# A change to a kernel

A Trainium2 kernel in raw Bass. Each change is traced through the code before it is run; then its result is given, and at the end why.

## The inputs

The reference program's inputs, by name, type and shape:

~~~text
L0_attn_x: float32 [8, 512, 128]
L0_attn_Wq: float32 [128, 128]
L0_attn_Wk: float32 [128, 128]
L0_attn_Wv: float32 [128, 128]
L0_attn_Wo: float32 [128, 128]
L0_attn_wA: float32 [128, 32]
L0_attn_wB: float32 [32, 128]
L0_attn_conv_w: float32 [128, 3]
L0_attn_beta_w: float32 [128, 16]
L0_attn_g_w: float32 [128, 16]
L0_attn_g_b: float32 [16]
L0_attn_qnorm_w: float32 [8]
L0_attn_knorm_w: float32 [8]
L0_ffn_keys: float32 [16, 128]
L0_ffn_w1: float32 [16, 512, 128]
L0_ffn_b1: float32 [16, 512]
L0_ffn_w2: float32 [16, 128, 512]
L0_ffn_b2: float32 [16, 128]
L0_ffn_rw: float32 [16, 128]
L0_ffn_rb: float32 [16]
L0_c: float32 [8, 128]
L0_wmod: float32 [128, 768]
L1_attn_W_in: float32 [128, 288]
L1_attn_w_conv: float32 [4, 1, 288]
L1_attn_b_conv: float32 [288]
L1_attn_theta: float32 [1, 1, 32, 4, 4]
L1_attn_decay_slopes: float32 [28]
L1_attn_anchor_slopes: float32 [4]
L1_attn_score_scale: float32 [32]
L1_attn_deriv_logits: float32 [3]
L1_attn_norm_scale: float32 [32]
L1_attn_W_re: float32 [16, 4]
L1_attn_W_im: float32 [16, 4]
L1_attn_W_out: float32 [128, 128]
L1_ffn_W_fc: float32 [512, 128]
L1_ffn_W_proj: float32 [128, 512]
L1_c: float32 [8, 128]
L1_wmod: float32 [128, 768]
~~~

## The kernel

This version passes the check below. Parts that the changes do not touch are left out, as marked.

~~~python
import numpy as np
import concourse.bass as bass
from concourse import mybir
from contextlib import ExitStack
F32, BF16 = mybir.dt.float32, mybir.dt.bfloat16
ACT, ALU, AX = mybir.ActivationFunctionType, mybir.AluOpType, mybir.AxisListType
B, T, D = 8, 512, 128
NT = T // 128
H, DH = 16, 8
G4 = 4
C = 16
NC = T // C
E, TOPK, F = 16, 4, 512
NF = F // 128
KH, HD, M = 32, 4, 4
# ... lines 16 to 28 left out
NCONST = const_columns()
# ... lines 30 to 61 left out
class Event:
    def __init__(self, sem, times=1):
        self.sem, self.times = sem, times
    def __call__(self, k=None):
        return self.sem, self.times if k is None else k + 1
def once(nc, name, times=1):
    return Event(nc.alloc_semaphore(name), times)
def semaphore_ranges(sems):
    runs = []
    for n in sorted(s.num for s in sems):
        if runs and runs[-1][-1] + 1 == n:
            runs[-1].append(n)
        else:
# ... lines 75 to 81 stand in the diff
    w = {}
    for k in names:
        shape = list(dram["s_" + k].shape)
        w[k] = ctx.enter_context(nc.sbuf_tensor("s_" + k, shape, F32))[tuple(slice(None) for _ in shape)]
    return w
def load_small(nc, dram, w, label):
    loaded = nc.alloc_semaphore(label + "_small")
    with nc.Block() as block:
        @block.sync
        def _(sp):
            for k in w:
                sp.dma_start(w[k], dram["s_" + k]).then_inc(loaded, 16)
            sp.wait_ge(loaded, 16 * len(w))
PHASES = "ABC"
def layer0_attention(nc, ps, xs, cst, wts, mods, gates, bounce):
    ctx = ExitStack()
    with ctx:
        def sb(name, shape, dt=F32):
            return ctx.enter_context(nc.sbuf_tensor("a_" + name, shape, dt))
        made = []
        def ev(name, n=1):
            made.append(ctx.enter_context(nc.semaphore("a_" + name)))
            return Event(made[-1], n)
# ... lines 105 to 111 left out
        stats, mv = sb("stats", [128, NT, 6]), sb("mv", [128, NT, 2])
        lnv, rstd = sb("lnv", [128, NT]), sb("rstd", [128, NT])
# ... lines 114 to 116 left out
        xn, hT, uA = front[:, 0:T].rearrange("p (t f) -> p t f", t=NT), front[:, T:2 * T], front[0:32, 2 * T:3 * T]
# ... lines 118 to 125 left out
        whole = sb("whole", [128, 4, T])
# ... lines 127 to 165 left out
        own, total = (yU[:, 64 * i:64 * i + 64].rearrange("p (t h) -> p t h", h=H) for i in range(2))
# ... lines 167 to 174 left out
        NJ = len(JOBS)
# ... lines 176 to 179 left out
        TBANK = [2, 3, 4, 7]
        ENDS = [2 * (i + 1) * (i + 2) - 1 for i in range(NT)]
        setup, setup_pool, go = once(nc, "a_setup", 5), once(nc, "a_setup_pool", 4), once(nc, "a_go")
        started, over = ev("started", 4), ev("over", 4)
        e_stats, e_mv, e_lnv, e_rstd, e_xn = ev("stats", NT), ev("mv", NT), ev("lnv"), ev("rstd"), ev("xn", NT)
        e_xT, e_hT, e_proj, e_uA = ev("xT"), ev("hT"), ev("proj", 7), ev("uA")
        e_sq, e_sum, e_log, e_inv = ev("sq", 3), ev("sum", 3), ev("log", 3), ev("inv", 3)
# ... lines 187 to 209 left out
        e_x, e_exp, e_pv = ev("x", NJ), ev("exp", NJ), ev("pv", NJ)
        e_rep, e_mulv, e_oi = ev("rep", C), ev("mulv", C), ev("oi", C)
        e_own, e_osum, e_onT, e_oT, e_raw = ev("own"), ev("osum", NT), ev("onT"), ev("oT"), ev("raw", NT)
        e_tail, e_y, e_out = ev("tail", 2 * NT + 1), ev("y"), ev("out")
        within = semaphore_ranges(made)
# ... lines 215 to 411 left out
            nc.vector.tensor_copy(identb[:, :], con("ident"))
# ... lines 413 to 658 left out
        def _(pe):
# ... lines 660 to 662 left out
            with pe.Fori(0, B) as b:
# ... lines 664 to 667 left out
                    last = nc.tensor.transpose(ps[:, 0, 128 * t:128 * t + 128], xn[:, t, :], con("ident"))
# ... lines 669 to 723 left out
                    last = nc.tensor.transpose(ps[:, 5, 128 * t:128 * t + 128], bw[:, 128 * t:128 * t + 128], con("ident"))
# ... lines 725 to 727 left out
                    last = nc.tensor.transpose(ps[:, 6, 128 * t:128 * t + 128], X2[:, 1, 128 * t:128 * t + 128], con("ident"))
# ... lines 729 to 731 left out
                    last = nc.tensor.transpose(ps[:, 7, 128 * t:128 * t + 128], vf[:, 128 * t:128 * t + 128], con("ident"))
# ... lines 733 to 849 left out
                def scores(n):
                    i, g, j = JOBS[n]
                    if n >= 3:
                        pe.wait_ge(*e_exp(n - 3))
# ... lines 854 to 870 left out
                def values(n):
                    i, g, j = JOBS[n]
                    pe.wait_ge(*e_exp(n))
                    if i >= 2 and g == 0 and j == i:
                        pe.wait_ge(*e_raw(i - 2))
                    for r in range(4):
                        v0 = (DH + 1) * (H * j + 4 * g + r)
                        last = mm(ps[32 * r:32 * r + 32, i % 2, 128 * g:128 * g + 128], vflat[:, v0:v0 + 32],
                                  Pt[:, n % 3, 128 * r:128 * r + 128], start=j == i, stop=j == 0,
                                  skip_group_check=True)
# ... lines 881 to 897 left out
                for i in range(NT):
                    mm(ps[:, TBANK[i], :].rearrange("p (h c) -> p h c", c=32)[:, :, 0:DH],
                       oi[:, 128 * i:128 * i + 128], con("ident"), start=False, stop=True,
                       skip_group_check=True).then_inc(e_osum.sem, 1)
                pe.wait_ge(*e_mulv())
                for t in range(NT):
                    pe.wait_ge(*e_tail(NT + 1 + t))
                    last = nc.tensor.transpose(ps[:, 5, 128 * t:128 * t + 128], on[:, 128 * t:128 * t + 128], con("ident"))
                last.then_inc(e_onT.sem, 1)
                pe.wait_ge(*e_oT())
                for t in range(NT):
                    last = mm(ps[:, 6, 128 * t:128 * t + 128], oT[:, 128 * t:128 * t + 128], wts["wo"], start=True,
                              stop=True, skip_group_check=True)
                last.then_inc(e_y.sem, 1)
# ... lines 912 to 1123 stand in the diff
        for k in range(KH):
            out[k, :, :, k, :] = wt.reshape(HD, M, HD)
        return out.reshape(128, M, 128)
    ns = v["L1_attn_norm_scale"].reshape(2, HD, M)
    tap = v["L1_attn_w_conv"][:, 0, :].T
    bc = v["L1_attn_b_conv"].reshape(-1, 1)
    t = np.arange(T, dtype=np.float32)[None, :]
    anchors = v["L1_attn_anchor_slopes"].shape[0]
    pos = np.where(np.arange(KH)[:, None] < KH - anchors, T - 1 - t, t).astype(np.float32)
    return {"s_win": v["L1_attn_W_in"], "s_wbd": np.stack([bd(v["L1_attn_W_re"]), bd(v["L1_attn_W_im"])], 1),
            "s_ns": np.tile(ns.transpose(1, 0, 2).reshape(HD, 2 * M), (KH, 1)),
# ... lines 1135 to 1139 left out
            "s_deriv": np.tile(v["L1_attn_deriv_logits"].reshape(1, 3), (128, 1)),
            "s_wout": v["L1_attn_W_out"], "s_fc": v["L1_ffn_W_fc"].T,
            "s_proj": v["L1_ffn_W_proj"].T.reshape(NF, 128, D).transpose(1, 0, 2)}
MAGIC = 1.5 * 2.0 ** 23
TURN = 6.283185
STEPS, DECAY, THRESHOLD = 5, 0.9, 1.0
def layer1(nc, dram, ps, xs, cst, mods, gates):
    ctx = ExitStack()
    with ctx:
        made = []
        wts = places(nc, ctx, dram, LAYER1_WEIGHTS)
        load_small(nc, dram, wts, "c")
        def sb(name, shape, dt=F32):
            return ctx.enter_context(nc.sbuf_tensor("c_" + name, shape, dt))
        def ev(name, n=1):
            made.append(ctx.enter_context(nc.semaphore("c_" + name)))
            return Event(made[-1], n)
# ... lines 1157 to 1159 left out
        stats, mv = sb("stats", [128, 2, NT, 6]), sb("mv", [128, 2, NT, 2])
        lnv, rstd, xn = sb("lnv", [128, 2, NT]), sb("rstd", [128, 2, NT]), sb("xn", [128, 2, NT, D])
        hT = sb("hT", [128, 2, T])
        val, gate, score = sb("val", [128, T]), sb("gate", [128, T]), sb("score", [KH, T])
# ... lines 1164 to 1168 left out
        ones, den, inv, ms = sb("ones", [128, T]), sb("den", [128, T]), sb("inv", [128, T]), sb("ms", [128, T])
        yT, ya = sb("yT", [128, T]), sb("ya", [128, T])
        rel, hid = sb("rel", [128, 2, T]), sb("hid", [128, NF, T])
        y, mem, spk, cnt = sb("y", [128, T]), sb("mem", [128, T]), sb("spk", [128, T]), sb("cnt", [128, T])
        setup, go = once(nc, "c_setup", 2), once(nc, "c_go")
        s_der, s_soft, s_th, s_time = once(nc, "c_der", 5), once(nc, "c_soft", 5), once(nc, "c_th", 2), once(nc, "c_time")
        started, over = ev("started", 4), ev("over", 4)
        e_stats, e_mv, e_lnv, e_rstd, e_xn = ev("stats", 2 * NT), ev("mv", 2 * NT), ev("lnv", 2), ev("rstd", 2), ev("xn", 2 * NT)
        e_xT, e_hT, e_z = ev("xT", 2), ev("hT", 2), ev("z", 3)
# ... lines 1178 to 1180 left out
        e_turn, e_round, e_frac, e_abs, e_sin = ev("turn", M), ev("round", M), ev("frac", M), ev("abs", M), ev("sin", 2 * M)
        e_prod, e_num, e_nsq, e_sum, e_mix = ev("prod", 2 * M), ev("num", 2 * M), ev("nsq", 2 * M), ev("sum", 2 * M), ev("mix")
        e_ms, e_rsq, e_y, e_o, e_oc, e_x = ev("ms", 2), ev("rsq", 2), ev("y", 3), ev("o"), ev("oc"), ev("x")
        e_h, e_rel, e_hid, e_f, e_fc = ev("h", NF), ev("rel", NF), ev("hid", NF), ev("f"), ev("fc")
        e_lif = ev("lif", 2 + 4 * (STEPS - 1) + 1)
        within = semaphore_ranges(made)
        block = ctx.enter_context(nc.Block())
        @block.sync
        def _(sp):
            with sp.Fori(0, B) as b:
                sp.sem_inc(go.sem, 1)
                sp.wait_ge(*started())
                sp.wait_ge(*over())
                for numbers in within:
                    sp.sem_clear(numbers)
        @block.gpsimd
        def _(po):
            nc.gpsimd.memset(ones[:, :], 1.0).then_inc(setup.sem, 1)
            with po.Fori(0, B) as b:
                po.wait_ge(go.sem, b + 1)
                po.sem_inc(started.sem, 1)
                po.sem_inc(over.sem, 1)
# ... lines 1203 to 1212 left out
            nc.scalar.activation(timew[:, :], wts["pos"], ACT.Exp, scale=sp0[:, 3:4]).then_inc(s_time.sem, 1)
# ... lines 1214 to 1406 left out
                        last = nc.tensor.transpose(ps[:, 0, 128 * t:128 * t + 128], xn[:, i, t, :], con("ident"))
# ... lines 1408 to 1440 left out
def prologue(nc, dram, ps, xs, cst, w, mods, gates):
    ctx = ExitStack()
    with ctx:
        def ev(name, n=1):
            return once(nc, "p_" + name, n)
# ... lines 1446 to 1448 left out
        wide = ctx.enter_context(nc.sbuf_tensor("p_wide", [128, 2 * B, 128], F32))
        raw = ctx.enter_context(nc.sbuf_tensor("p_raw", [128, 4, B, D], F32))
        e_load, e_exp, e_silu, e_wide, e_mod, e_modc = ev("load", 16), ev("exp"), ev("silu", 3), ev("wide"), ev("mod"), ev("modc")
        e_gate, e_gatec, e_sign = ev("gate", 8), ev("gatec", 8), ev("sign", 4)
# ... lines 1453 to 1455 left out
        def _(sp):
            sp.dma_start(ct[:, :, :], dram["ct"]).then_inc(e_load.sem, 16)
            sp.dma_start(wmod[:, :, :], dram["wmod"]).then_inc(e_load.sem, 16)
            sp.dma_start(cst[:, :], dram["const"]).then_inc(e_load.sem, 16)
            for k in small:
                sp.dma_start(w[k[2:]], dram[k]).then_inc(e_load.sem, 16)
            sp.dma_start(xs[:, :, :], dram["x"].rearrange("b (t p) d -> p (b t) d", p=128)).then_inc(e_load.sem, 16)
        total = 16 * (4 + len(small))
        @block.scalar
        def _(act):
            act.wait_ge(e_load.sem, total)
            nc.scalar.activation(et[:, :, :], ct[:, :, :], ACT.Exp, scale=-1.0).then_inc(e_exp.sem, 1)
        @block.vector
        def _(ve):
            ve.wait_ge(*e_exp())
            nc.vector.tensor_scalar(et[:, :, :], et[:, :, :], 1.0, None, ALU.add).then_inc(e_silu.sem, 1)
            ve.wait_ge(*e_silu(0))
            nc.vector.reciprocal(et[:, :, :], et[:, :, :]).then_inc(e_silu.sem, 1)
# ... lines 1474 to 1476 left out
            nc.vector.tensor_copy(wide[:, :, :], ct[:, :, :].rearrange("p l b -> p (l b)").unsqueeze(2)
                                  .broadcast_to([128, 2 * B, 128])).then_inc(e_wide.sem, 1)
# ... lines 1479 to 1485 left out
            for j in range(8):
                ve.wait_ge(*e_gate(j))
                nc.vector.tensor_copy(raw[:, j // 2, 4 * (j % 2):4 * (j % 2) + 4, :],
                                      ps[:, j, :].rearrange("p (b d) -> p b d", d=D)).then_inc(e_gatec.sem, 1)
            ve.wait_ge(*e_gatec())
            nc.vector.tensor_scalar(gates[:, :, :, :], raw[:, :, :, :], 0.0, 2.0, ALU.is_ge, ALU.mult).then_inc(e_sign.sem, 1)
# ... lines 1492 to 1495 left out
            nc.vector.tensor_scalar(raw[:, :, :, :], raw[:, :, :, :], 0.25, None, ALU.max).then_inc(e_sign.sem, 1)
# ... lines 1497 to 1503 left out
        def _(pe):
            pe.wait_ge(*e_silu())
            pe.wait_ge(e_load.sem, total)
            for l in range(2):
                for j in range(6):
                    o = (6 * l + j) * B
                    last = nc.tensor.matmul(ps[:, 0, o:o + B], wmod[:, l, 128 * j:128 * j + 128], ct[:, l, :],
                                            start=True, stop=True, skip_group_check=True)
            last.then_inc(e_mod.sem, 1)
            pe.wait_ge(*e_wide())
            pe.wait_ge(*e_modc())
            for j in range(8):
                l, which = j // 4, j // 2 % 2
                col = (2, 5)[which] * D
                for c in range(4):
# ... lines 1519 to 1525 stand in the diff
        xs = ctx.enter_context(nc.sbuf_tensor("xs", [128, B * NT, D], F32))
        cst = ctx.enter_context(nc.sbuf_tensor("cst", [128, NCONST], F32))
        mods = ctx.enter_context(nc.sbuf_tensor("mods", [128, 4, 2, B], F32))
        gates = ctx.enter_context(nc.sbuf_tensor("gates", [128, 4, B, D], F32))
        with ExitStack() as ctx_a:
            w = places(nc, ctx_a, dram, ATTENTION_WEIGHTS)
            prologue(nc, dram, ps, xs, cst, w, mods, gates)
# ... lines 1533 to 1539 stand in the diff
        block = ctx.enter_context(nc.Block())
        @block.sync
        def _(sp):
            sp.dma_start(out.rearrange("b (t p) d -> p (b t) d", p=128), xs[:, :, :]).then_inc(stored, 16)
            sp.wait_ge(stored, 16)
def layouts(v):
    c = np.ascontiguousarray
    def col(a):
        return c(np.asarray(a, np.float32).reshape(-1, 1))
# ... lines 1549 to 1561 left out
    return {k: c(a) for k, a in out.items()}
def kernel(**inputs):
    import concourse.bacc as bacc
    from concourse.bass_utils import run_bass_kernel_spmd
    nc = bacc.Bacc("TRN2", target_bir_lowering=False, num_devices=1)
    arrays = layouts({k: np.asarray(a) for k, a in inputs.items()})
    dram = {k: nc.dram_tensor("in_" + k, a.shape, mybir.dt.from_np(a.dtype), kind="ExternalInput").ap()
            for k, a in arrays.items()}
    out = nc.dram_tensor("out_0", (B, T, D), F32, kind="ExternalOutput").ap()
# ... lines 1571 to 1576 stand in the diff
~~~

## The check

Each version is built for the chip and then run in the instruction-level simulator with its race detector on. The run must end, and the outputs must be finite and agree with the reference within bounds. A version can fail by a data race, a semaphore race, a deadlock, NaN or inf, wrong values, a read of memory that it has not written, or a refusal by the build. The simulator fills memory that was never written with NaN and refuses most reads of bytes that still belong to an earlier tile.

## Change 1, to the kernel above

~~~diff
--- before.py
+++ after.py
@@ -75,7 +75,7 @@
             runs.append([n])
     return [range(r[0], r[-1] + 1) for r in runs]
 ATTENTION_WEIGHTS = ("wq", "wk", "wv", "wo", "wA", "wB", "conv", "beta", "g", "g_b", "qn", "kn")
-EXPERT_WEIGHTS = ("b1", "b2", "keys", "rw", "rb")
+EXPERT_WEIGHTS = ("b2", "keys", "rw", "rb", "route")
 LAYER1_WEIGHTS = ("win", "wbd", "ns", "tapv", "tapg", "taps", "bcv", "bcg", "bcs", "theta", "pos", "slope", "sscale",
                   "deriv", "wout", "fc", "proj")
 def places(nc, ctx, dram, names):
@@ -912,212 +912,385 @@
                 pe.wait_ge(*e_y())
                 pe.sem_inc(over.sem, 1)
 def layouts_experts(v):
-    return {"w1": v["L0_ffn_w1"].transpose(2, 0, 1),
-            "w2": v["L0_ffn_w2"].transpose(2, 0, 1).reshape(NF, 128, E, D).transpose(1, 2, 0, 3),
-            "s_b1": v["L0_ffn_b1"].reshape(E, NF, 128).transpose(2, 0, 1).reshape(128, E * NF),
+    w1 = v["L0_ffn_w1"].transpose(2, 0, 1)
+    w2 = v["L0_ffn_w2"].transpose(2, 0, 1).reshape(NF, 128, E, D).transpose(1, 2, 0, 3).reshape(128, E, NF * D)
+    b1 = v["L0_ffn_b1"].reshape(E, NF, 128).transpose(2, 0, 1)
+    return {"wexp": np.concatenate([w1, w2, b1], 2),
             "s_b2": v["L0_ffn_b2"], "s_keys": v["L0_ffn_keys"].T, "s_rw": v["L0_ffn_rw"].T,
-            "s_rb": v["L0_ffn_rb"].reshape(1, E)}
-def layer0_experts(nc, dram, ps, xs, cst, mods, gates):
+            "s_rb": v["L0_ffn_rb"].reshape(1, E), "s_route": route_constants()}
+PAGE = 128
+PAGES = B * T * TOPK // PAGE + E
+WE = F + NF * D + NF
+AT_B1 = F + NF * D
+def route_constants():
+    p = np.arange(128)[:, None]
+    n = np.arange(B * NT)
+    below = p < np.arange(128)[None, :]
+    fresh = np.broadcast_to(np.tile(n > 0, E)[None, :], (128, E * B * NT))
+    before = np.broadcast_to((TOPK * n)[None, :], (128, B * NT))
+    number = np.broadcast_to(np.arange(PAGES)[None, :], (128, PAGES))
+    return np.concatenate([below, fresh, before, number], 1).astype(np.float32)
+def layer0_experts(nc, dram, ps, xs, cst, mods, gates, hrows, yrows):
     ctx = ExitStack()
     with ctx:
-        made = []
         wts = places(nc, ctx, dram, EXPERT_WEIGHTS)
         load_small(nc, dram, wts, "b")
         def sb(name, shape, dt=F32):
             return ctx.enter_context(nc.sbuf_tensor("b_" + name, shape, dt))
         def ev(name, n=1):
-            made.append(ctx.enter_context(nc.semaphore("b_" + name)))
-            return Event(made[-1], n)
+            return Event(ctx.enter_context(nc.semaphore("b_" + name)), n)
+        NTT = B * NT
+        I32 = mybir.dt.int32
         ident = cst[:, CONST["ident"][0]:CONST["ident"][1]]
-        w1, w2 = sb("w1", [128, E, F]), sb("w2", [128, E, NF, D])
+        route = wts["route"]
+        below, fresh = route[:, 0:128], route[:, 128:128 + E * NTT]
+        before, number = route[:, 128 + E * NTT:128 + E * NTT + NTT], route[:, 128 + E * NTT + NTT:]
+        we, stage = sb("w", [128, E, WE]), sb("stage", [128, 2, WE])
         kr, ksq, ones = sb("kr", [128, E]), sb("ksq", [128, E]), sb("ones", [128, 128])
         minus, krow = sb("minus", [128, E]), sb("krow", [1, E])
-        stats, mv = sb("stats", [128, NT, 6]), sb("mv", [128, NT, 2])
-        lnv, rstd, xn = sb("lnv", [128, NT]), sb("rstd", [128, NT]), sb("xn", [128, NT, D])
-        hT, hsq = sb("hT", [128, T]), sb("hsq", [128, T])
-        logit, left = sb("logit", [128, NT, E + TOPK]), sb("left", [128, NT, E + TOPK])
-        top, shifted, chosen = sb("top", [128, NT, 8]), sb("shifted", [128, NT, E]), sb("chosen", [128, NT, E])
-        raw, total, share = sb("raw", [128, NT, E]), sb("total", [128, NT]), sb("share", [128, NT, E])
-        shareT, acc, ya = sb("shareT", [E, T]), sb("acc", [128, NT, D]), sb("ya", [128, NT, D])
-        hid = sb("hid", [128, 2 * NF, T])
-        HB = [2, 3, 4, 5]
-        setup, go, setup_row = once(nc, "b_setup", 6), once(nc, "b_go"), once(nc, "b_row")
-        loaded = [once(nc, f"b_loaded{e}", 32) for e in range(E)]
-        started, over = ev("started", 4), ev("over", 4)
-        e_stats, e_mv, e_lnv, e_rstd, e_xn = ev("stats", NT), ev("mv", NT), ev("lnv"), ev("rstd"), ev("xn", NT)
-        e_xT, e_hT, e_hsq, e_log, e_logc = ev("xT"), ev("hT"), ev("hsq"), ev("log"), ev("logc")
-        e_top, e_left, e_shift, e_chosen, e_exp = ev("top", NT), ev("left", NT), ev("shift"), ev("chosen"), ev("exp")
-        e_share, e_shareT, e_shareTc, e_b2 = ev("share", 4), ev("shareT"), ev("shareTc"), ev("b2")
-        e_hid, e_gelu, e_out, e_acc = ev("hid", E * NF), ev("gelu", E * NF), ev("out", E), ev("acc", 1 + E * NT)
-        e_end = ev("end")
-        within = semaphore_ranges(made)
+        stats, mv = sb("stats", [128, NTT, 6]), sb("mv", [128, NTT, 2])
+        lnv, rstd, xn = sb("lnv", [128, NTT]), sb("rstd", [128, NTT]), sb("xn", [128, 2, NT, D])
+        hT, hsq = sb("hT", [128, 2, T]), sb("hsq", [128, 2, T])
+        htok = sb("htok", [128, NTT, D])
+        logit, left = sb("logit", [128, 2, NT, E + TOPK]), sb("left", [128, 2, NT, E + TOPK])
+        top, shifted = sb("top", [128, 2, NT, 8]), sb("shifted", [128, 2, NT, E])
+        raw, total = sb("raw", [128, 2, NT, E]), sb("total", [128, 2, NT])
+        chosen, share = sb("chosen", [128, NTT, E]), sb("share", [128, NTT, E])
+        cum, pos = sb("cum", [128, E, NTT]), sb("pos", [128, E, NTT])
+        seq, rank, sel = sb("seq", [128, NTT, E]), sb("rank", [128, NTT, E]), sb("sel", [128, 2, NTT, E])
+        slot_f, slot = sb("slot_f", [128, TOPK, NTT]), sb("slot", [128, TOPK, NTT], I32)
+        share4 = sb("share4", [128, TOPK, NTT])
+        need, pages, base, end = sb("need", [128, E]), sb("pages", [128, E]), sb("base", [128, E]), sb("end", [128, E])
+        past, owner_f, owner = sb("past", [1, PAGES, E]), sb("owner_f", [1, PAGES]), sb("owner", [1, PAGES], I32)
+        DEEP = 6
+        hrow, hTp = sb("hrow", [128, DEEP, D]), sb("hTp", [128, 2, PAGE])
+        hid, orow = sb("hid", [128, 2, NF, PAGE]), sb("orow", [128, DEEP, D])
+        shareT = sb("shareT", [E, 2, T])
+        got = we[:, :, :].rearrange("p e c -> p (e c)")[:, 0:2 * NT * TOPK * D]\
+            .rearrange("p (i t k d) -> p i t k d", i=2, t=NT, k=TOPK)
+        acc, ya = sb("acc", [128, 2, NT, D]), sb("ya", [128, 2, NT, D])
+        setup, setup_row = ev("setup", 6), ev("row", 2)
+        e_loaded = ev("loaded", 16 * E)
+        e_stats, e_mv, e_lnv, e_rstd, e_xn = ev("stats", NTT), ev("mv", NTT), ev("lnv"), ev("rstd"), ev("xn", NTT)
+        e_xT, e_hT, e_hsq, e_log, e_logc = ev("xT", B), ev("hT", B), ev("hsq", B), ev("log", B), ev("logc", B)
+        e_back, e_htok = ev("back", B), ev("htok", B)
+        e_top, e_left, e_shift, e_chosen, e_exp = ev("top", NTT), ev("left", NTT), ev("shift", B), ev("chosen", B), ev("exp", B)
+        e_share = ev("share", 4 * B)
+        e_count, e_seq, e_cum, e_need, e_pos, e_rank = ev("count", 2), ev("seq"), ev("cum", 2), ev("need", 4), ev("pos", 2), ev("rank", 2)
+        e_sel, e_slotf, e_slot = ev("sel", 2 * TOPK), ev("slotf", TOPK), ev("slot", TOPK)
+        e_share4, e_past, e_owner = ev("share4", TOPK), ev("past", 3), ev("owner")
+        e_sent = ev("sent", 16 * TOPK * NTT)
+        e_hrow = [ev(f"hrow{i}") for i in range(DEEP)]
+        e_kept = [ev(f"kept{i}") for i in range(DEEP)]
+        e_turn, e_turned, e_stage = ev("turn", PAGES), ev("turned", PAGES), ev("stage", PAGES)
+        e_hid, e_gelu, e_out, e_row = ev("hid", PAGES), ev("gelu", PAGES), ev("out", PAGES), ev("orow", PAGES)
+        e_got = [ev(f"got{i}") for i in range(2)]
+        e_shareT, e_shareTc, e_b2 = ev("shareT", B), ev("shareTc", B), ev("b2", B)
+        BATCH = NT * TOPK
+        e_acc, e_gate, e_end = ev("acc", B * BATCH), ev("gate", B), ev("end", B)
         block = ctx.enter_context(nc.Block())
         @block.sync
         def _(sp):
             for e in range(E):
-                sp.dma_start(w1[:, e, :], dram["w1"][:, e, :]).then_inc(loaded[e].sem, 16)
-                sp.dma_start(w2[:, e, :, :], dram["w2"][:, e, :, :]).then_inc(loaded[e].sem, 16)
-            sp.wait_ge(*setup_row())
-            with sp.Fori(0, B) as b:
-                sp.sem_inc(go.sem, 1)
-                sp.wait_ge(*started())
-                sp.wait_ge(*over())
-                for numbers in within:
-                    sp.sem_clear(numbers)
+                sp.dma_start(we[:, e, :], dram["wexp"][:, e, :]).then_inc(e_loaded.sem, 16)
+            sp.wait_ge(*e_sent())
+            for p in range(PAGES + DEEP + 2):
+                if p < PAGES:
+                    if p >= DEEP:
+                        sp.wait_ge(*e_turn(p - DEEP))
+                    sp.dma_start(hrow[:, p % DEEP, :], hrows[PAGE * p:PAGE * p + PAGE, :])\
+                        .then_inc(e_hrow[p % DEEP].sem, 16)
+                q = p - DEEP - 2
+                if q >= 0:
+                    sp.wait_ge(*e_row(q))
+                    sp.dma_start(yrows[PAGE * q:PAGE * q + PAGE, :], orow[:, q % DEEP, :])\
+                        .then_inc(e_kept[q % DEEP].sem, 16)
         @block.gpsimd
         def _(po):
             nc.gpsimd.memset(ones[:, :], 1.0).then_inc(setup.sem, 1)
             nc.gpsimd.memset(minus[:, :], -1.0).then_inc(setup.sem, 1)
-            with po.Fori(0, B) as b:
-                po.wait_ge(go.sem, b + 1)
-                po.sem_inc(started.sem, 1)
-                po.sem_inc(over.sem, 1)
+            po.wait_ge(*e_htok())
+            for k in range(TOPK):
+                po.wait_ge(*e_slot(k))
+                for n in range(NTT):
+                    nc.gpsimd.indirect_dma_start(hrows, bass.IndirectOffsetOnAxis(slot[:, k, n:n + 1], 0), htok[:, n, :],
+                                                 None).then_inc(e_sent.sem, 16)
+            po.wait_ge(*e_owner())
+            po.wait_ge(*e_loaded())
+            for p in range(PAGES):
+                e = po.value_load(owner[0:1, p:p + 1], min_val=0, max_val=E - 1)
+                if p >= 2:
+                    po.wait_ge(*e_out(p - 2))
+                nc.gpsimd.tensor_copy(stage[:, p % 2, :], we[:, bass.ds(e, 1), :]).then_inc(e_stage.sem, 1)
+            for i in range(DEEP):
+                po.wait_ge(e_kept[i].sem, 16 * len(range(i, PAGES, DEEP)))
+            for b in range(B):
+                if b >= 2:
+                    po.wait_ge(*e_acc((b - 1) * BATCH - 1))
+                for t in range(NT):
+                    for k in range(TOPK):
+                        n = b * NT + t
+                        nc.gpsimd.indirect_dma_start(got[:, b % 2, t, k, :], None, yrows,
+                                                     bass.IndirectOffsetOnAxis(slot[:, k, n:n + 1], 0))\
+                            .then_inc(e_got[b % 2].sem, 16)
         @block.scalar
         def _(act):
             nc.scalar.activation(ksq[:, :], wts["keys"], ACT.Square).then_inc(setup.sem, 1)
-            with act.Fori(0, B) as b:
-                act.wait_ge(go.sem, b + 1)
-                act.sem_inc(started.sem, 1)
-                act.wait_ge(*e_mv())
-                nc.scalar.activation(lnv[:, :], mv[:, :, 1], ACT.Ln, bias=1e-5).then_inc(e_lnv.sem, 1)
-                act.wait_ge(*e_lnv())
-                nc.scalar.activation(rstd[:, :], lnv[:, :], ACT.Exp, scale=-0.5).then_inc(e_rstd.sem, 1)
-                act.wait_ge(*e_xT())
-                nc.scalar.activation(hT[:, :], ps[:, 0, :], ACT.Identity, bias=mods[:, 1, 1, bass.ds(b, 1)],
-                                     scale=mods[:, 1, 0, bass.ds(b, 1)]).then_inc(e_hT.sem, 1)
-                act.wait_ge(*e_hT())
-                nc.scalar.activation(hsq[:, :], hT[:, :], ACT.Square).then_inc(e_hsq.sem, 1)
-                act.wait_ge(*e_shift())
-                nc.scalar.activation(raw[:, :, :], shifted[:, :, :], ACT.Exp).then_inc(e_exp.sem, 1)
-                for e in range(E):
-                    for f in range(NF):
-                        n = e * NF + f
-                        act.wait_ge(*e_hid(n))
-                        if e >= 2:
-                            act.wait_ge(*e_out(e - 2))
-                        nc.scalar.activation(hid[:, n % (2 * NF), :], ps[:, HB[f], :], ACT.Gelu,
-                                             bias=wts["b1"][:, n:n + 1]).then_inc(e_gelu.sem, 1)
-                act.sem_inc(over.sem, 1)
+            act.wait_ge(*e_mv())
+            nc.scalar.activation(lnv[:, :], mv[:, :, 1], ACT.Ln, bias=1e-5).then_inc(e_lnv.sem, 1)
+            act.wait_ge(*e_lnv())
+            nc.scalar.activation(rstd[:, :], lnv[:, :], ACT.Exp, scale=-0.5).then_inc(e_rstd.sem, 1)
+            for b in range(B + 1):
+                if b < B:
+                    act.wait_ge(*e_xT(b))
+                    if b >= 2:
+                        act.wait_ge(*e_back(b - 2))
+                    nc.scalar.activation(hT[:, b % 2, :], ps[:, b % 2, :], ACT.Identity, bias=mods[:, 1, 1, b:b + 1],
+                                         scale=mods[:, 1, 0, b:b + 1]).then_inc(e_hT.sem, 1)
+                    act.wait_ge(*e_hT(b))
+                    nc.scalar.activation(hsq[:, b % 2, :], hT[:, b % 2, :], ACT.Square).then_inc(e_hsq.sem, 1)
+                if b:
+                    c = b - 1
+                    act.wait_ge(*e_back(c))
+                    nc.scalar.copy(htok[:, NT * c:NT * c + NT, :],
+                                   ps[:, 4 + c % 2, :].rearrange("p (t d) -> p t d", d=D)).then_inc(e_htok.sem, 1)
+                    act.wait_ge(*e_shift(c))
+                    if c >= 2:
+                        act.wait_ge(*e_share(4 * (c - 2)))
+                    nc.scalar.activation(raw[:, c % 2, :, :], shifted[:, c % 2, :, :], ACT.Exp).then_inc(e_exp.sem, 1)
+            for p in range(PAGES):
+                act.wait_ge(*e_hid(p))
+                if p >= 2:
+                    act.wait_ge(*e_out(p - 2))
+                for f in range(NF):
+                    last = nc.scalar.activation(hid[:, p % 2, f, :], ps[:, p % 2, 128 * f:128 * f + 128], ACT.Gelu,
+                                                bias=stage[:, p % 2, AT_B1 + f:AT_B1 + f + 1])
+                last.then_inc(e_gelu.sem, 1)
         @block.vector
         def _(ve):
             nc.vector.tensor_scalar(kr[:, :], wts["keys"], 2.0, None, ALU.mult).then_inc(setup.sem, 1)
             ve.wait_ge(setup.sem, 4)
             nc.vector.tensor_tensor(kr[:, :], kr[:, :], wts["rw"], ALU.add).then_inc(setup.sem, 1)
-            nc.vector.memset(logit[:, :, :], 3e38).then_inc(setup.sem, 1)
+            nc.vector.memset(logit[:, :, :, :], 3e38).then_inc(setup.sem, 1)
+            for n in range(NTT):
+                nc.vector.bn_stats(stats[:, n, :], xs[:, n, :]).then_inc(e_stats.sem, 1)
+            for n in range(NTT):
+                ve.wait_ge(*e_stats(n))
+                nc.vector.bn_aggr(mv[:, n, :], stats[:, n, :]).then_inc(e_mv.sem, 1)
             ve.wait_ge(*setup())
-            ve.wait_ge(setup_row.sem, 1)
-            nc.vector.tensor_tensor(krow[:, :], ps[0:1, 0, 0:E], wts["rb"], ALU.add).then_inc(setup_row.sem, 1)
-            with ve.Fori(0, B) as b:
-                ve.wait_ge(go.sem, b + 1)
-                ve.sem_inc(started.sem, 1)
-                for t in range(NT):
-                    nc.vector.bn_stats(stats[:, t, :], xs[:, bass.ds(b * NT + t, 1), :]).then_inc(e_stats.sem, 1)
-                ve.wait_ge(*e_stats())
-                for t in range(NT):
-                    nc.vector.bn_aggr(mv[:, t, :], stats[:, t, :]).then_inc(e_mv.sem, 1)
-                ve.wait_ge(*e_rstd())
-                ve.wait_ge(*e_mv())
-                for t in range(NT):
-                    nc.vector.tensor_scalar(xn[:, t, :], xs[:, bass.ds(b * NT + t, 1), :], mv[:, t, 0:1],
-                                            rstd[:, t:t + 1], ALU.subtract, ALU.mult).then_inc(e_xn.sem, 1)
-                ve.wait_ge(*e_log())
-                nc.vector.tensor_copy(logit[:, :, 0:E], ps[:, 1, 0:NT * E].rearrange("p (t e) -> p t e", e=E))\
+            ve.wait_ge(*setup_row(0))
+            nc.vector.tensor_tensor(krow[:, :], ps[0:1, 2, 0:E], wts["rb"], ALU.add).then_inc(setup_row.sem, 1)
+            ve.wait_ge(*e_rstd())
+            ve.wait_ge(*e_mv())
+            for b in range(B + 1):
+                if b < B:
+                    if b >= 2:
+                        ve.wait_ge(*e_xT(b - 2))
+                    for t in range(NT):
+                        n = b * NT + t
+                        nc.vector.tensor_scalar(xn[:, b % 2, t, :], xs[:, n, :], mv[:, n, 0:1], rstd[:, n:n + 1],
+                                                ALU.subtract, ALU.mult).then_inc(e_xn.sem, 1)
+                if not b:
+                    continue
+                c = b - 1
+                i, tiles = c % 2, slice(NT * c, NT * c + NT)
+                ve.wait_ge(*e_log(c))
+                nc.vector.tensor_copy(logit[:, i, :, 0:E], ps[:, 2 + i, 0:NT * E].rearrange("p (t e) -> p t e", e=E))\
                     .then_inc(e_logc.sem, 1)
-                ve.wait_ge(*e_logc())
-                for t in range(NT):
-                    nc.vector.max(top[:, t, :], logit[:, t, :]).then_inc(e_top.sem, 1)
-                ve.wait_ge(*e_top())
-                nc.vector.tensor_tensor(shifted[:, :, :], logit[:, :, 0:E],
-                                        top[:, :, TOPK:TOPK + 1].broadcast_to([128, NT, E]),
+                ve.wait_ge(*e_logc(c))
+                for t in range(NT):
+                    nc.vector.max(top[:, i, t, :], logit[:, i, t, :]).then_inc(e_top.sem, 1)
+                ve.wait_ge(*e_top(c * NT + NT - 1))
+                if c >= 2:
+                    ve.wait_ge(*e_exp(c - 2))
+                nc.vector.tensor_tensor(shifted[:, i, :, :], logit[:, i, :, 0:E],
+                                        top[:, i, :, TOPK:TOPK + 1].broadcast_to([128, NT, E]),
                                         ALU.subtract).then_inc(e_shift.sem, 1)
                 for t in range(NT):
-                    nc.vector.match_replace(left[:, t, :], top[:, t, :], logit[:, t, :], -3e38).then_inc(e_left.sem, 1)
-                ve.wait_ge(*e_left())
-                nc.vector.tensor_tensor(chosen[:, :, :], left[:, :, 0:E], logit[:, :, 0:E], ALU.not_equal)\
+                    nc.vector.match_replace(left[:, i, t, :], top[:, i, t, :], logit[:, i, t, :], -3e38).then_inc(e_left.sem, 1)
+                ve.wait_ge(*e_left(c * NT + NT - 1))
+                nc.vector.tensor_tensor(chosen[:, tiles, :], left[:, i, :, 0:E], logit[:, i, :, 0:E], ALU.not_equal)\
                     .then_inc(e_chosen.sem, 1)
-                ve.wait_ge(*e_exp())
-                ve.wait_ge(*e_chosen())
-                nc.vector.tensor_tensor(share[:, :, :], raw[:, :, :], chosen[:, :, :], ALU.mult).then_inc(e_share.sem, 1)
-                ve.wait_ge(*e_share(0))
-                nc.vector.tensor_reduce(total[:, :], share[:, :, :], AX.X, ALU.add).then_inc(e_share.sem, 1)
-                ve.wait_ge(*e_share(1))
-                nc.vector.reciprocal(total[:, :], total[:, :]).then_inc(e_share.sem, 1)
-                ve.wait_ge(*e_share(2))
-                nc.vector.tensor_tensor(share[:, :, :], share[:, :, :],
-                                        total[:, :].unsqueeze(2).broadcast_to([128, NT, E]),
+                ve.wait_ge(*e_exp(c))
+                ve.wait_ge(*e_chosen(c))
+                nc.vector.tensor_tensor(share[:, tiles, :], raw[:, i, :, :], chosen[:, tiles, :], ALU.mult).then_inc(e_share.sem, 1)
+                ve.wait_ge(*e_share(4 * c))
+                nc.vector.tensor_reduce(total[:, i, :], share[:, tiles, :], AX.X, ALU.add).then_inc(e_share.sem, 1)
+                ve.wait_ge(*e_share(4 * c + 1))
+                nc.vector.reciprocal(total[:, i, :], total[:, i, :]).then_inc(e_share.sem, 1)
+                ve.wait_ge(*e_share(4 * c + 2))
+                nc.vector.tensor_tensor(share[:, tiles, :], share[:, tiles, :],
+                                        total[:, i, :].unsqueeze(2).broadcast_to([128, NT, E]),
                                         ALU.mult).then_inc(e_share.sem, 1)
-                ve.wait_ge(*e_shareT())
-                nc.vector.tensor_copy(shareT[:, :], ps[0:E, 0, :]).then_inc(e_shareTc.sem, 1)
-                ve.wait_ge(*e_b2())
-                nc.vector.tensor_copy(acc[:, :, :], ps[:, 1, :].rearrange("p (t d) -> p t d", d=D)).then_inc(e_acc.sem, 1)
-                for e in range(E):
-                    ve.wait_ge(*e_out(e))
+            def line(ap):
+                return ap.rearrange("p a b -> p (a b)")
+            nc.vector.tensor_tensor_scan(line(seq[:, :, :]), line(chosen[:, :, :]), line(chosen[:, :, :]), 0.0, ALU.add,
+                                         ALU.max).then_inc(e_seq.sem, 1)
+            ve.wait_ge(*e_count(0))
+            nc.vector.tensor_tensor_scan(line(cum[:, :, :]), fresh, ps[:, 6, :], 0.0, ALU.mult, ALU.add).then_inc(e_cum.sem, 1)
+            ve.wait_ge(*e_seq())
+            nc.vector.tensor_tensor(rank[:, :, :], seq[:, :, :], before.unsqueeze(2).broadcast_to([128, NTT, E]),
+                                    ALU.subtract).then_inc(e_rank.sem, 1)
+            ve.wait_ge(*e_cum(0))
+            nc.vector.tensor_scalar(need[:, :], cum[:, :, NTT - 1], (PAGE - 1) / 2, 1.0 / PAGE, ALU.add,
+                                    ALU.mult).then_inc(e_need.sem, 1)
+            ve.wait_ge(*e_need(0))
+            nc.vector.tensor_scalar(pages[:, :], need[:, :], MAGIC, -MAGIC, ALU.add, ALU.add).then_inc(e_need.sem, 1)
+            ve.wait_ge(*e_need(1))
+            nc.vector.tensor_tensor_scan(end[:, :], ones[:, 0:E], pages[:, :], 0.0, ALU.mult, ALU.add).then_inc(e_need.sem, 1)
+            nc.vector.tensor_tensor(line(cum[:, :, :]), line(cum[:, :, :]), ps[:, 6, :], ALU.subtract).then_inc(e_cum.sem, 1)
+            ve.wait_ge(*e_need(2))
+            nc.vector.tensor_tensor(base[:, :], end[:, :], pages[:, :], ALU.subtract).then_inc(e_need.sem, 1)
+            ve.wait_ge(*e_cum())
+            ve.wait_ge(*e_count())
+            nc.vector.tensor_tensor(line(pos[:, :, :]), line(cum[:, :, :]), ps[:, 7, :], ALU.add).then_inc(e_pos.sem, 1)
+            ve.wait_ge(*e_rank(0))
+            nc.vector.tensor_tensor(rank[:, :, :], rank[:, :, :], chosen[:, :, :], ALU.mult).then_inc(e_rank.sem, 1)
+            ve.wait_ge(*e_need())
+            ve.wait_ge(*e_pos(0))
+            nc.vector.scalar_tensor_tensor(pos[:, :, :], base[:, :].unsqueeze(2).broadcast_to([128, E, NTT]), float(PAGE),
+                                           pos[:, :, :], ALU.mult, ALU.add).then_inc(e_pos.sem, 1)
+            ve.wait_ge(*e_rank())
+            ve.wait_ge(*e_pos())
+            for k in range(TOPK):
+                nc.vector.scalar_tensor_tensor(sel[:, k % 2, :, :], rank[:, :, :], k + 1.0,
+                                               pos[:, :, :].rearrange("p e n -> p n e"), ALU.is_equal,
+                                               ALU.mult).then_inc(e_sel.sem, 1)
+                ve.wait_ge(*e_sel(k))
+                nc.vector.tensor_reduce(slot_f[:, k, :], sel[:, k % 2, :, :], AX.X, ALU.add).then_inc(e_slotf.sem, 1)
+                ve.wait_ge(*e_slotf(k))
+                nc.vector.tensor_copy(slot[:, k, :], slot_f[:, k, :]).then_inc(e_slot.sem, 1)
+            nc.vector.tensor_tensor(past[:, :, :], number[0:1, :].unsqueeze(2).broadcast_to([1, PAGES, E]),
+                                    end[0:1, :].unsqueeze(1).broadcast_to([1, PAGES, E]), ALU.is_ge).then_inc(e_past.sem, 1)
+            ve.wait_ge(*e_past(0))
+            nc.vector.tensor_reduce(owner_f[:, :], past[:, :, :], AX.X, ALU.add).then_inc(e_past.sem, 1)
+            ve.wait_ge(*e_past(1))
+            nc.vector.tensor_scalar(owner_f[:, :], owner_f[:, :], E - 1.0, None, ALU.min).then_inc(e_past.sem, 1)
+            ve.wait_ge(*e_past())
+            nc.vector.tensor_copy(owner[:, :], owner_f[:, :]).then_inc(e_owner.sem, 1)
+            for k in range(TOPK):
+                nc.vector.scalar_tensor_tensor(sel[:, k % 2, :, :], rank[:, :, :], k + 1.0, share[:, :, :], ALU.is_equal,
+                                               ALU.mult).then_inc(e_sel.sem, 1)
+                ve.wait_ge(*e_sel(TOPK + k))
+                nc.vector.tensor_reduce(share4[:, k, :], sel[:, k % 2, :, :], AX.X, ALU.add).then_inc(e_share4.sem, 1)
+            for p in range(PAGES + 2):
+                if p < PAGES:
+                    ve.wait_ge(*e_turn(p))
+                    if p >= 2:
+                        ve.wait_ge(*e_hid(p - 2))
+                    nc.vector.tensor_copy(hTp[:, p % 2, :], ps[:, 2 + p % 2, 0:PAGE]).then_inc(e_turned.sem, 1)
+                r = p - 2
+                if r >= 0:
+                    ve.wait_ge(*e_out(r))
+                    if r >= DEEP:
+                        ve.wait_ge(e_kept[r % DEEP].sem, 16 * (r // DEEP))
+                    nc.vector.tensor_copy(orow[:, r % DEEP, :], ps[:, 4 + r % 2, 0:D]).then_inc(e_row.sem, 1)
+            ve.wait_ge(*e_share4())
+            for b in range(B):
+                i = b % 2
+                ve.wait_ge(*e_shareT(b))
+                if b >= 2:
+                    ve.wait_ge(*e_b2(b - 2))
+                nc.vector.tensor_copy(shareT[:, i, :], ps[0:E, i, :]).then_inc(e_shareTc.sem, 1)
+                ve.wait_ge(*e_b2(b))
+                ve.wait_ge(e_got[i].sem, 16 * BATCH * (b // 2 + 1))
+                if b >= 2:
+                    ve.wait_ge(*e_gate(b - 2))
+                for k in range(TOPK):
                     for t in range(NT):
-                        ve.wait_ge(*e_acc(0 if e == 0 else (e - 1) * NT + t + 1))
-                        nc.vector.scalar_tensor_tensor(acc[:, t, :], ps[:, 6 + e % 2, 128 * t:128 * t + 128],
-                                                       share[:, t, e:e + 1], acc[:, t, :], ALU.mult,
-                                                       ALU.add).then_inc(e_acc.sem, 1)
-                ve.wait_ge(*e_acc())
-                nc.vector.tensor_tensor(ya[:, :, :], acc[:, :, :],
-                                        gates[:, 1, bass.ds(b, 1), :].broadcast_to([128, NT, D]),
-                                        ALU.mult).then_inc(e_end.sem, 1)
-                ve.wait_ge(*e_end())
-                xb = xs[:, bass.ds(b * NT, NT), :]
-                nc.vector.tensor_tensor(xb, xb, ya[:, :, :], ALU.add).then_inc(over.sem, 1)
+                        n = b * NT + t
+                        if k:
+                            ve.wait_ge(*e_acc(b * BATCH + (k - 1) * NT + t))
+                        add = acc[:, i, t, :] if k else ps[:, 2 + i, 128 * t:128 * t + 128]
+                        nc.vector.scalar_tensor_tensor(acc[:, i, t, :], got[:, i, t, k, :], share4[:, k, n:n + 1], add,
+                                                       ALU.mult, ALU.add).then_inc(e_acc.sem, 1)
+                ve.wait_ge(*e_acc(b * BATCH + BATCH - 1))
+                if b >= 2:
+                    ve.wait_ge(*e_end(b - 2))
+                nc.vector.tensor_tensor(ya[:, i, :, :], acc[:, i, :, :],
+                                        gates[:, 1, b:b + 1, :].broadcast_to([128, NT, D]),
+                                        ALU.mult).then_inc(e_gate.sem, 1)
+                ve.wait_ge(*e_gate(b))
+                xb = xs[:, b * NT:b * NT + NT, :]
+                nc.vector.tensor_tensor(xb, xb, ya[:, i, :, :], ALU.add).then_inc(e_end.sem, 1)
         @block.tensor
         def _(pe):
             mm = nc.tensor.matmul
             pe.wait_ge(*setup())
-            mm(ps[0:1, 0, 0:E], minus[:, 0:1], ksq[:, :], start=True, stop=True).then_inc(setup_row.sem, 1)
-            pe.wait_ge(setup_row.sem, 2)
-            with pe.Fori(0, B) as b:
-                pe.wait_ge(go.sem, b + 1)
-                pe.sem_inc(started.sem, 1)
-                pe.wait_ge(*e_xn())
-                for t in range(NT):
-                    last = nc.tensor.transpose(ps[:, 0, 128 * t:128 * t + 128], xn[:, t, :], ident)
-                last.then_inc(e_xT.sem, 1)
-                pe.wait_ge(*e_hsq())
+            mm(ps[0:1, 2, 0:E], minus[:, 0:1], ksq[:, :], start=True, stop=True).then_inc(setup_row.sem, 1)
+            pe.wait_ge(*setup_row())
+            for b in range(B + 1):
+                if b < B:
+                    pe.wait_ge(*e_xn(b * NT + NT - 1))
+                    if b >= 2:
+                        pe.wait_ge(*e_hT(b - 2))
+                    for t in range(NT):
+                        last = nc.tensor.transpose(ps[:, b % 2, 128 * t:128 * t + 128], xn[:, b % 2, t, :], ident)
+                    last.then_inc(e_xT.sem, 1)
+                if not b:
+                    continue
+                c = b - 1
+                pe.wait_ge(*e_hsq(c))
+                if c >= 2:
+                    pe.wait_ge(*e_logc(c - 2))
                 for t in range(NT):
                     tok = slice(128 * t, 128 * t + 128)
-                    out = ps[:, 1, E * t:E * t + E]
-                    mm(out, hT[:, tok], kr[:, :], start=True, stop=False, skip_group_check=True)
+                    out = ps[:, 2 + c % 2, E * t:E * t + E]
+                    mm(out, hT[:, c % 2, tok], kr[:, :], start=True, stop=False, skip_group_check=True)
                     mm(out, ones[0:1, :], krow[:, :], start=False, stop=False, skip_group_check=True)
-                    last = mm(out, hsq[:, tok], minus[:, :], start=False, stop=True, skip_group_check=True)
+                    last = mm(out, hsq[:, c % 2, tok], minus[:, :], start=False, stop=True, skip_group_check=True)
                 last.then_inc(e_log.sem, 1)
-                def hidden(e):
-                    pe.wait_ge(*loaded[e]())
+                if c >= 2:
+                    pe.wait_ge(*e_htok(c - 2))
+                for t in range(NT):
+                    last = nc.tensor.transpose(ps[:, 4 + c % 2, 128 * t:128 * t + 128],
+                                               hT[:, c % 2, 128 * t:128 * t + 128], ident)
+                last.then_inc(e_back.sem, 1)
+            pe.wait_ge(*e_chosen())
+            by_expert = chosen[:, :, :].rearrange("p n e -> p e n")
+            mm(ps[:, 6, :], ones[:, :], by_expert, start=True, stop=True).then_inc(e_count.sem, 1)
+            mm(ps[:, 7, :], below, by_expert, start=True, stop=True).then_inc(e_count.sem, 1)
+            for p in range(PAGES + 2):
+                if p < PAGES:
+                    pe.wait_ge(e_hrow[p % DEEP].sem, 16 * (p // DEEP + 1))
+                    if p >= 2:
+                        pe.wait_ge(*e_turned(p - 2))
+                    nc.tensor.transpose(ps[:, 2 + p % 2, 0:PAGE], hrow[:, p % DEEP, :], ident).then_inc(e_turn.sem, 1)
+                q = p - 1
+                if 0 <= q < PAGES:
+                    pe.wait_ge(*e_turned(q))
+                    pe.wait_ge(*e_stage(q))
+                    if q >= 2:
+                        pe.wait_ge(*e_gelu(q - 2))
                     for f in range(NF):
-                        if e:
-                            pe.wait_ge(*e_gelu((e - 1) * NF + f))
-                        mm(ps[:, HB[f], :], w1[:, e, 128 * f:128 * f + 128], hT[:, :], start=True,
-                           stop=True).then_inc(e_hid.sem, 1)
-                def outputs(e):
-                    pe.wait_ge(*e_gelu(e * NF + NF - 1))
-                    if e >= 2:
-                        pe.wait_ge(*e_acc((e - 1) * NT))
-                    for t in range(NT):
-                        for f in range(NF):
-                            last = mm(ps[:, 6 + e % 2, 128 * t:128 * t + 128],
-                                      hid[:, (e * NF + f) % (2 * NF), 128 * t:128 * t + 128], w2[:, e, f, :],
-                                      start=f == 0, stop=f == NF - 1, skip_group_check=True)
+                        last = mm(ps[:, q % 2, 128 * f:128 * f + 128], stage[:, q % 2, 128 * f:128 * f + 128],
+                                  hTp[:, q % 2, :], start=True, stop=True, skip_group_check=True)
+                    last.then_inc(e_hid.sem, 1)
+                r = p - 2
+                if r >= 0:
+                    pe.wait_ge(*e_gelu(r))
+                    if r >= 2:
+                        pe.wait_ge(*e_row(r - 2))
+                    for f in range(NF):
+                        last = mm(ps[:, 4 + r % 2, 0:D], hid[:, r % 2, f, :], stage[:, r % 2, F + D * f:F + D * f + D],
+                                  start=f == 0, stop=f == NF - 1, skip_group_check=True)
                     last.then_inc(e_out.sem, 1)
-                hidden(0)
-                pe.wait_ge(*e_share())
-                for t in range(NT):
-                    last = nc.tensor.transpose(ps[0:E, 0, 128 * t:128 * t + 128], share[:, t, :], ident)
+            pe.wait_ge(*e_gelu())
+            pe.wait_ge(*e_turned())
+            for b in range(B):
+                i = b % 2
+                if b >= 2:
+                    pe.wait_ge(*e_shareTc(b - 2))
+                for t in range(NT):
+                    last = nc.tensor.transpose(ps[0:E, i, 128 * t:128 * t + 128], share[:, b * NT + t, :], ident)
                 last.then_inc(e_shareT.sem, 1)
-                pe.wait_ge(*e_shareTc())
-                for t in range(NT):
-                    last = mm(ps[:, 1, 128 * t:128 * t + 128], shareT[:, 128 * t:128 * t + 128], wts["b2"], start=True,
+                pe.wait_ge(*e_shareTc(b))
+                if b >= 2:
+                    pe.wait_ge(*e_acc((b - 1) * BATCH - 1))
+                for t in range(NT):
+                    last = mm(ps[:, 2 + i, 128 * t:128 * t + 128], shareT[:, i, 128 * t:128 * t + 128], wts["b2"], start=True,
                               stop=True, skip_group_check=True)
                 last.then_inc(e_b2.sem, 1)
-                for e in range(E):
-                    if e + 1 < E:
-                        hidden(e + 1)
-                    outputs(e)
-                pe.wait_ge(*e_out())
-                pe.sem_inc(over.sem, 1)
 def layouts_layer1(v):
     def bd(wt):
         out = np.zeros((KH, HD, M, KH, HD), np.float32)
@@ -1519,7 +1692,7 @@
                     last = nc.tensor.matmul(ps[:, j, 128 * c:128 * c + 128], wide[:, l * B + 4 * (j % 2) + c, :],
                                             wmod[:, l, col:col + D], start=True, stop=True, skip_group_check=True)
                 last.then_inc(e_gate.sem, 1)
-def program(nc, dram, out, bounce, phases="ABC"):
+def program(nc, dram, out, bounce, rows, phases="ABC"):
     ctx = ExitStack()
     with ctx:
         ps = ctx.enter_context(nc.psum_tensor("ps", [128, 8, 512], F32))
@@ -1533,7 +1706,7 @@
             if "A" in phases:
                 layer0_attention(nc, ps, xs, cst, w, mods, gates, bounce)
         if "B" in phases:
-            layer0_experts(nc, dram, ps, xs, cst, mods, gates)
+            layer0_experts(nc, dram, ps, xs, cst, mods, gates, *rows)
         if "C" in phases:
             layer1(nc, dram, ps, xs, cst, mods, gates)
         stored = nc.alloc_semaphore("stored")
@@ -1571,6 +1744,7 @@
     bounce = [[nc.dram_tensor(f"parts_{x}{l}", (3, 128, width), BF16, kind="Internal").ap()
                for x, width in (("q", T if l == 3 else T // 2), ("k", 6 * 128 if l == 3 else T // 2))]
               for l in range(4)]
-    program(nc, dram, out, bounce, PHASES)
+    rows = [nc.dram_tensor(f"rows_{x}", (PAGES * PAGE, D), F32, kind="Internal").ap() for x in "hy"]
+    program(nc, dram, out, bounce, rows, PHASES)
     r = run_bass_kernel_spmd(nc, [{"in_" + k: a for k, a in arrays.items()}], core_ids=[0])
     return r.results[0]["out_0"]
~~~

### Trace

1. The diff, hunk by hunk.
 - `EXPERT_WEIGHTS` loses `b1` and gains `route`.
 - `layouts_experts` packs `w1`, `w2`, `b1` into `wexp`, with WE = 512 + 512 + 4 = 1028 columns. `PAGES` = 8·512·4/128 + 16 = 144.
 - `layer0_experts` changes from dense to routed. It scatters into `hrows`, runs 144 pages of 128 rows, stores `yrows`, then gathers. All eight PSUM banks are used. The semaphores come from `nc.semaphore`, and `made`, `go`, `started`, `over` and the clears are gone.
 - `program` and `kernel` add two Internal DRAM tensors of 18432 x 128 F32 and pass them as `*rows`.

2. Names and layouts. `s_route` has 128 + 512 + 32 + 144 = 816 columns, and the slices in `layer0_experts` take the same widths. `b1` sits at AT_B1 = 1024, which is where ACT reads its bias. `w2` flattens as f·D + d, which matches `F + D * f`. `MAGIC` is defined later at module level, before any call. These close.

3. Space, roughly, per partition: `we` 65792, `stage` 8224, `xs` and `gates` 32768, `htok` 16384, `past` 9216, the rest about 63 KB, giving near 196000 bytes before `cst`. NCONST is defined in omitted lines, so the total cannot be formed. About 17 KB stay for `cst` under the 208 KiB limit.

4. Setup counts. `setup` is 6: `ones`, `minus`, `ksq`, two on `kr`, and the `logit` memset. `ve.wait_ge(setup.sem, 4)` can be met only by the first four, because the last two follow it on VectorE. `setup_row` gets 1 from PE and 1 from `krow`. Closed.

5. Router pipeline, b = 0, 1, 2, 8. At b = 2, PE waits `e_xn(11)` and `e_hT(0)` before writing bank 0 again. ACT waits `e_back(0)` before rewriting `hT[:, 0]`, and `e_back(0)` follows the logit matmuls that read `hsq[:, 0]`. Logit bank 2 is rewritten at c = 2 after `e_logc(0)`, and bank 4 after `e_htok(0)`. At b = 8 only c = 7 runs on each engine. ACT needs `e_xT(b)`, which PE issues before `e_log(b-1)`, so no cycle forms.

6. Are the slots right? `seq` scans `chosen + state`, then max with `chosen`, which is a running sum. Minus 4n it gives ranks 1 to 4, and the product with `chosen` zeroes the others. `cum` restarts where `fresh` is 0, at n = 0 of each expert. Subtracting `ps[:, 6, :]` makes it exclusive, and `below` adds the strict prefix within the tile. Pages: (c + 63.5)/128 rounded gives 0 for c = 0, 1 for 1 and for 128, and 2 for 129. `base * 128` is added, so the slots are distinct and stay below 18432. The owner counts ends at or below p and is clamped to 15. Closed.

7. Is the last write of `share` (e_share 32) seen by the later read that forms `share4`? No wait names 32, but VectorE later waits on `e_seq`, raised by a later instruction of its own FIFO. The Trainium skill's VectorE page says one intervening DVE op removes the same-engine stale read, and many stand between. It closes on ordering.

8. Page loop, p = 0, 6, 143. SP loads slot 0 at p = 0 and again at p = 6 after `e_turn(0)`. PE waits 16 on `e_hrow[0]` and 32 for page 6; the second DMA is issued only after the first was consumed, so increments cannot mix. SP at p = 8 waits `e_row(0)`, which needs turns 0 to 2, already fed. Stores cover q = 0 to 143. `orow` slot reuse at r = 6 waits `e_kept[0]` at 16. `stage` reuse at p = 2 waits `e_out(0)`, after the GELU that read its bias. Closed.

9. Banks in that loop: 0/1 hidden, guarded by `e_gelu(q - 2)`; 2/3 turns, by `e_turned(p - 2)`; 4/5 outputs, by `e_row(r - 2)`. The tail waits `e_gelu()` and `e_turned()` before reusing 0 to 3. At b = 2, `e_acc(15)` covers all 16 additions of batch 0. Closed.

10. `got` lies over `we`: 2·4·4·128 = 4096 of 16448 columns. Pool gathers only after every `e_kept`, hence after all `stage` copies have been used. `e_got[i]` asks 256 per batch visit, and batch b + 2 waits `e_acc`. Closed.

11. Who writes `hrows` before SP reads it? The only writers are `indirect_dma_start(hrows, ... slot[:, k, n:n + 1] ...)`: 4·32 DMAs of 128 distinct rows, 16384 rows. SP then reads `hrows[PAGE * p:PAGE * p + PAGE, :]` for all 144 pages, 18432 rows. `e_sent` orders the read after the scatters but adds no rows. So 2048 rows are read without any writer, whatever the routing: the padding of each expert's last page, and whole pages past the final `end`. No printed line fills the tensor, which is `kind="Internal"`.

12. What do those rows carry? The simulator puts NaN in unwritten memory. A padding row reaches `hrow`, is transposed against `ident`, and enters `hTp`. If the transpose moves values, the NaN stays in that token's column, through `hid` to its own row of `orow` and `yrows`, which no slot gathers. The skill describes a transpose as `in.T @ identity` with transpose mode on; it does not say whether NaN stays confined. If products are summed, NaN times 0 spreads over the whole page, including genuine tokens. In either case NaN passes through PE, ACT and VectorE on the way.

13. Remaining places. The 128 scatters in flight write one DRAM tensor, but at distinct rows by step 6, so a detector working on true addresses sees no overlap. The `b_` semaphores are released without the clears that earlier stood in the loop, and layer 1 enters new ones; whether release clears them is not shown, so this stays open.

14. Weighing. The slot arithmetic, banks and ring waits close. The certain finding is step 11: 2048 unwritten rows are read on every schedule, and they hold NaN. The open semaphore release is met later. A pass would require the NaN to stay in discarded rows unnoticed. The forecast is NaN on the way, first seen in the page loop.

Verdict before the run: it produces NaN or inf (chance of passing: 39 in 100).

### Result

The version produced NaN or inf.

~~~text
NonfiniteError: rows_h has 4480 nan elements, 27.34375%
~~~

## Trying a fix

Step 11 found this. `rows_h` is `hrows`; 27.34375% being 4480 elements makes the read 16384, one page of 128 rows, with 35 rows unwritten. The repair must supply finite rows before the scatters, because routing decides which remain padding.

~~~diff
--- before.py
+++ after.py
@@ -971,4 +971,5 @@
         acc, ya = sb("acc", [128, 2, NT, D]), sb("ya", [128, 2, NT, D])
         setup, setup_row = ev("setup", 6), ev("row", 2)
+        e_zero, e_fill = ev("zero"), ev("fill", 16 * (PAGES // DEEP))
         e_loaded = ev("loaded", 16 * E)
         e_stats, e_mv, e_lnv, e_rstd, e_xn = ev("stats", NTT), ev("mv", NTT), ev("lnv"), ev("rstd"), ev("xn", NTT)
@@ -994,4 +995,8 @@
             for e in range(E):
                 sp.dma_start(we[:, e, :], dram["wexp"][:, e, :]).then_inc(e_loaded.sem, 16)
+            sp.wait_ge(*e_zero())
+            blank = hrows.rearrange("(r p) d -> p r d", p=PAGE)
+            for i in range(PAGES // DEEP):
+                sp.dma_start(blank[:, DEEP * i:DEEP * i + DEEP, :], orow[:, :, :]).then_inc(e_fill.sem, 16)
             sp.wait_ge(*e_sent())
             for p in range(PAGES + DEEP + 2):
@@ -1010,4 +1015,6 @@
             nc.gpsimd.memset(ones[:, :], 1.0).then_inc(setup.sem, 1)
             nc.gpsimd.memset(minus[:, :], -1.0).then_inc(setup.sem, 1)
+            nc.gpsimd.memset(orow[:, :, :], 0.0).then_inc(e_zero.sem, 1)
+            po.wait_ge(*e_fill())
             po.wait_ge(*e_htok())
             for k in range(TOPK):
~~~

The 24 fills of six pages cover all 144 pages, and Pool waits for 384 before any scatter, so each page row is zero or a token. `orow` is rewritten only after the chain through `e_sent`, page loads and PE, and adds no space. Two more semaphores are needed. The main risks are a fault the NaN hid: values left in the `b_` semaphores for layer 1, the routing arithmetic, or the detector's view of the indirect DMAs. Chance of passing: 70 in 100.

The patched version passed the check.

The run confirms that rows zeroed before the scatters cure the fault: every row that SP loads now has a writer. The patched version was not run on a chip. No arithmetic of the routed experts is given up. The scatters now wait for all 24 fills, which SP issues behind the weight loads. `yrows` needs no fill: the stores cover all 144 pages before Pool gathers.

## Why change 1 failed

The deciding rule is the checker's: the simulator fills memory that was never written with NaN, and a load of such rows fails whether or not their results are used later. Before the change the experts ran dense, on tiles in SBUF and PSUM that were written whole, and no DRAM buffer of rows stood between them.

On a chip (not run) padding rows end in `yrows` rows that no slot gathers. Harm would need stale non-finite bytes that the transpose spreads across a page.

The trace in hindsight. Step 11 decided it, and it holds.

Step 12's path beyond the load, through PE, ACT and VectorE, was not run: the error names `rows_h` itself, so its question whether the transpose spreads NaN stays unanswered.

Step 3 rested on the omitted NCONST, and step 13 on unseen release behaviour. The patched version adds no tile, keeps those semaphores without the old clears, and leaves the scatters unordered among themselves; its pass answers both steps for the checker only.

To carry over. When dense work becomes pages padded per expert, compare the rows scattered into the DRAM buffer with the rows the fixed page loop loads, and find a writer, ordered before the loads, for the difference. If that writer also covers rows that the scatters write, it must be ordered before the scatters.
